# A change to a kernel

A Trainium2 kernel in raw Bass. Each change is traced through the code before it is run; then its result is given, and at the end why.

## The inputs

From the reference program:

~~~python
kernel_name = 'mk_rec_standalone_d1_rec_r8_9eeb9f'
~~~

The reference program's inputs, by name, type and shape:

~~~text
r_dx: float32 [512, 13]
r_sx: int32 [512, 26]
L0_rec_emb_table: float32 [26, 12500, 64]
L0_rec_att_w_W: float32 [64, 64]
L0_rec_att_w_b: float32 [64]
L0_rec_att_d_W: float32 [64, 1]
L0_rec_att_d_b: float32 [1]
L0_rec_bn_gamma: float32 [77]
L0_rec_bn_beta: float32 [77]
L0_rec_w1: float32 [77, 256]
L0_rec_b1: float32 [256]
L0_rec_w2: float32 [256, 128]
L0_rec_b2: float32 [128]
L0_rec_w3: float32 [128, 64]
L0_rec_b3: float32 [64]
L0_rec_wf: float32 [64, 1]
L0_rec_bf: float32 [1]
~~~

## The kernel

This version passes the check below.

~~~python
import concourse.bass as bass
from concourse import mybir
from contextlib import ExitStack
F32 = mybir.dt.float32
F32R = mybir.dt.float32r
I32 = mybir.dt.int32
ALU = mybir.AluOpType
ACT = mybir.ActivationFunctionType
AX = mybir.AxisListType
B, F, V, D, A, ND = 512, 26, 12500, 64, 64, 13
H1, H2, H3 = 256, 128, 64
FEA = D + ND
EPS = 1e-5
H, C, K, T = 2, 4, 16, 4
BH = B // H
Q = 32
NDELTA = F // 2 - 1
NFULL = NDELTA * F
NPAIR = F * (F - 1) // 2
FW = F + NDELTA
U = K // 2
OPENING = 2
RING = 4
NB = 4
KB = K // NB
SPLIT = (4, 6, 8, 10, 12, 14)
NP2 = NPAIR + NPAIR % 2
assert T * K * H * C == B and C * Q == 128 and H * D == 128 and NFULL + F // 2 == NPAIR
def afm_kernel(nc, dx, sx, table, att_w, att_wb, att_d, att_db, gamma, beta,
               w1, b1, w2, b2, w3, b3, wf, bf, out):
    with ExitStack() as ctx:
        def sb(name, shape, dt=F32):
            return ctx.enter_context(nc.sbuf_tensor(name, shape, dt))
        def ps(name, shape):
            return ctx.enter_context(nc.psum_tensor(name, shape, F32))
        def sem(name):
            return ctx.enter_context(nc.semaphore(name))
        ident = sb("ident", [128, 128])
        att_w_diag = sb("att_w_diag", [128, 128])
        att_bias = sb("att_bias", [128, 1])
        att_d_slide = sb("att_d_slide", [128, 2 * (K - 1) + Q])
        score_bias = sb("score_bias", [128, 1])
        w1_sb = sb("w1_sb", [FEA, H1])
        w2_sb = sb("w2_sb", [128, H1 // 128, H2])
        w3_sb = sb("w3_sb", [H2, H3])
        wf_sb = sb("wf_sb", [H3, 1])
        b1_sb = sb("b1_sb", [128, H1 // 128])
        b2_sb = sb("b2_sb", [H2, 1])
        b3_sb = sb("b3_sb", [H3, 1])
        bf_sb = sb("bf_sb", [1, 1])
        gamma_sb = sb("gamma_sb", [FEA, 1])
        beta_sb = sb("beta_sb", [FEA, 1])
        eps_sb = sb("eps_sb", [FEA, 1])
        dx_rows = sb("dx_rows", [128, T, FEA])
        sx_raw = sb("sx_raw", [128, C, F], I32)
        field_base = sb("field_base", [128, F], I32)
        sx_wrap = sb("sx_wrap", [128, C, F])
        sx_pos = sb("sx_pos", [128, C, F])
        sx_clip = sb("sx_clip", [128, C, F])
        rows_f = sb("rows_f", [128, C, Q])
        rows_all = sb("rows_all", [128, 128], I32)
        rows_now = sb("rows_now", [128, K * H], I32)
        emb = sb("emb", [128, K, H, D])
        emb_keep = sb("emb_keep", [128, K, H, D])
        emb_t = sb("emb_t", [128, T * K, C, FW])
        prod = sb("prod", [128, RING, C, NPAIR])
        hid = sb("hid", [128, RING, C, NPAIR])
        att_w_high = sb("att_w_high", [128, 128], F32R)
        att_w_low = sb("att_w_low", [128, 128], F32R)
        prod_high = sb("prod_high", [128, 2, C, NP2], F32R)
        prod_low = sb("prod_low", [128, 2, C, NP2], F32R)
        neg_max = sb("neg_max", [128, 2])
        expd = sb("expd", [128, NPAIR])
        denom = sb("denom", [128, 2])
        att_skew = sb("att_skew", [128, F, FW])
        att_compact = sb("att_compact", [128, F, Q])
        att_diag = sb("att_diag", [128, Q, C, F])
        pooled_i = sb("pooled_i", [128, 2, KB * C, F])
        pooled = sb("pooled", [128, T * K * C])
        feat = sb("feat", [FEA, B])
        bn_raw = sb("bn_raw", [FEA, T * H, 6])
        bn_mv = sb("bn_mv", [FEA, 2])
        bn_tmp = sb("bn_tmp", [FEA, 5])
        feat_n = sb("feat_n", [FEA, B])
        h1 = sb("h1", [128, H1 // 128, B])
        h2 = sb("h2", [H2, B])
        h3 = sb("h3", [H3, B])
        prob = sb("prob", [1, B])
        credit = sb("credit", [1, 3])
        z_ps = ps("z_ps", [128, C, 512])
        s_ps = ps("s_ps", [128, 512])
        tr_ps = ps("tr_ps", [128, 512])
        g_ps = ps("g_ps", [128, 512])
        x_ps = ps("x_ps", [128, 512])
        l2_ps, l3_ps = (g_ps, tr_ps), (x_ps, s_ps)
        sx_loaded = sem("sx_loaded")
        consts_made = sem("consts_made")
        zeros_made = sem("zeros_made")
        att_loaded = sem("att_loaded")
        dense_loaded = sem("dense_loaded")
        rows_step = sem("rows_step")
        rows_turned = sem("rows_turned")
        rows_ready = sem("rows_ready")
        rows_here = sem("rows_here")
        gathered = [sem(f"gathered{u}") for u in range(U)]
        kept = [sem(f"kept{u}") for u in range(U)]
        first_gathered = [sem(f"first_gathered{u}") for u in range(OPENING)]
        first_turned = sem("first_turned")
        first_emb_t_ready = sem("first_emb_t_ready")
        turned = sem("turned")
        emb_t_ready = sem("emb_t_ready")
        prod_ready = sem("prod_ready")
        w_split = sem("w_split")
        high_ready = sem("high_ready")
        low_ready = sem("low_ready")
        z_ready = sem("z_ready")
        hid_ready = sem("hid_ready")
        scored = sem("scored")
        max_step = sem("max_step")
        exp_done = sem("exp_done")
        inv_done = sem("inv_done")
        skew_done = sem("skew_done")
        fold_done = sem("fold_done")
        diag_ready = sem("diag_ready")
        compact_ready = sem("compact_ready")
        spread_ready = sem("spread_ready")
        g_ready = sem("g_ready")
        g_used = sem("g_used")
        pooled_done = sem("pooled_done")
        dx_turned = sem("dx_turned")
        feat_ready = sem("feat_ready")
        stats_done = sem("stats_done")
        bn_step = sem("bn_step")
        neg_mean = sem("neg_mean")
        std_done = sem("std_done")
        feat_n_ready = [sem(f"feat_n_ready{h}") for h in range(H)]
        l1_done = [sem(f"l1_done{h}") for h in range(H)]
        h1_ready = [[sem(f"h1_ready{h}{m}") for m in range(H1 // 128)] for h in range(H)]
        l2_done = [sem(f"l2_done{h}") for h in range(H)]
        h2_ready = [sem(f"h2_ready{h}") for h in range(H)]
        l3_done = [sem(f"l3_done{h}") for h in range(H)]
        h3_ready = [sem(f"h3_ready{h}") for h in range(H)]
        logit_done = [sem(f"logit_done{h}") for h in range(H)]
        prob_ready = sem("prob_ready")
        stored = sem("stored")
        POOL_ROUNDS, LAST_POOL_ROUNDS, OWN_POOL_ROUNDS = [6, 8, 10, 12], [5, 6, 7, 8], [15]
        PART_ROUNDS = K // 2
        PART_BATCHES = NB // 2
        HIGH_AHEAD = 3
        OWN_EXP, OWN_MAX = 2, 4
        WARM_GATHER, WARM_PRODUCT, WARM_SOFTMAX, WARM_NORM = 10, 5, 16, 10
        N_ATT, N_DENSE = 16 * 7, 16 * 13
        def landed(t, u):
            return (t + 1) * 64 - 32 if u < OPENING else (t + 1) * 64
        def blocks(engine, body):
            body(0, True, False)
            with engine.Fori(1, T - 1) as t:
                body(t, False, False)
            body(T - 1, False, True)
        def spread_diagonal(engine, c, copy):
            engine.wait_ge(compact_ready, 1)
            quad, rows = slice(Q * c, Q * (c + 1)), slice(PART_ROUNDS * H, Q)
            copy(att_diag[quad, rows, c, :].rearrange("p m i -> p i m"),
                 att_compact[quad, :, rows]).then_inc(spread_ready, 1)
        block = ctx.enter_context(nc.Block())
        @block.sync
        def _(sp):
            sp.dma_start(sx_raw[:, :, :], sx.rearrange("(g c) f -> g c f", c=C)).then_inc(sx_loaded, 16)
            sp.wait_ge(zeros_made, 2)
            for h in range(H):
                p = h * D
                sp.dma_start(att_w_diag[p:p + D, h * A:(h + 1) * A], att_w).then_inc(att_loaded, 16)
                sp.dma_start(att_d_slide[p:p + D, 2 * (K - 1) + h:2 * (K - 1) + h + 1],
                             att_d).then_inc(att_loaded, 16)
                sp.dma_start(att_bias[p:p + D, :], att_wb.rearrange("(a n) -> a n", n=1)).then_inc(att_loaded, 16)
            sp.dma_start(score_bias[:, :], att_db.partition_broadcast(128)).then_inc(att_loaded, 16)
            sp.dma_start(w1_sb[:, :], w1).then_inc(dense_loaded, 16)
            sp.dma_start(w2_sb[:, :, :], w2.rearrange("(m p) n -> p m n", p=128)).then_inc(dense_loaded, 16)
            sp.dma_start(w3_sb[:, :], w3).then_inc(dense_loaded, 16)
            sp.dma_start(wf_sb[:, :], wf).then_inc(dense_loaded, 16)
            for m in range(H1 // 128):
                sp.dma_start(b1_sb[:, m:m + 1],
                             b1[m * 128:(m + 1) * 128].rearrange("(p n) -> p n", n=1)).then_inc(dense_loaded, 16)
            sp.dma_start(b2_sb[:, :], b2.rearrange("(p n) -> p n", n=1)).then_inc(dense_loaded, 16)
            sp.dma_start(b3_sb[:, :], b3.rearrange("(p n) -> p n", n=1)).then_inc(dense_loaded, 16)
            sp.dma_start(bf_sb[:, :], bf.rearrange("(p n) -> p n", n=1)).then_inc(dense_loaded, 16)
            sp.dma_start(gamma_sb[:, :], gamma.rearrange("(p n) -> p n", n=1)).then_inc(dense_loaded, 16)
            sp.dma_start(beta_sb[:, :], beta.rearrange("(p n) -> p n", n=1)).then_inc(dense_loaded, 16)
            sp.wait_ge(zeros_made, 3)
            for hh in range(2):
                sp.dma_start(dx_rows[:, 2 * hh:2 * hh + 2, D:FEA],
                             dx.rearrange("(t p) n -> p t n", p=128)[:, 2 * hh:2 * hh + 2, :]).then_inc(dense_loaded, 16)
            def body(t, first, last):
                for u in range(U):
                    if first:
                        sp.wait_ge(turned, u + 1)
                    else:
                        sp.wait_ge(g_ready, (t - 1) * NB + (u // (U // NB) + 1))
                    if last:
                        sp.wait_ge(turned, t * U + (u + 1))
                    sp.dma_start(emb_keep[:, 2 * u:2 * u + 2, :, :],
                                 emb[:, 2 * u:2 * u + 2, :, :]).then_inc(kept[u], 16)
            blocks(sp, body)
            sp.wait_ge(prob_ready, H)
            sp.dma_start(out.rearrange("(a n) -> a n", a=1), prob[:, :]).then_inc(stored, 16)
            sp.wait_ge(stored, 16)
        @block.gpsimd
        def _(pool):
            nc.gpsimd.iota(field_base[:, :], pattern=[[V, F]], base=0, channel_multiplier=0).then_inc(consts_made, 1)
            nc.gpsimd.memset(ident[:, :], 0.0).then_inc(consts_made, 1)
            nc.gpsimd.memset(eps_sb[:, :], EPS).then_inc(consts_made, 1)
            pool.wait_ge(consts_made, 3)
            nc.gpsimd.affine_select(out=ident[:, :], in_=ident[:, :], compare_op=ALU.not_equal, fill=1.0,
                                    base=0, pattern=[[-1, 128]], channel_multiplier=1).then_inc(consts_made, 1)
            def body(t, first, last):
                if first:
                    pool.wait_ge(rows_ready, 1)
                else:
                    for u in range(U):
                        pool.wait_ge(gathered[u], landed(t - 1, u))
                    pool.wait_ge(rows_ready, 2)
                    pool.wait_ge(kept[0], t * 16)
                    nc.gpsimd.tensor_copy(rows_now[:, :], rows_all[:, bass.ds(t * (K * H), K * H)]).then_inc(rows_here, 16)
                    pool.wait_ge(rows_ready, 2)
                    pool.wait_ge(rows_here, t * 16)
                for k in range(K):
                    u = k // 2
                    if not first and k % 2 == 0 and k > 0:
                        pool.wait_ge(rows_ready, 2)
                        pool.wait_ge(kept[u], t * 16)
                    for h in range(H):
                        nc.gpsimd.indirect_dma_start(
                            emb[:, k, h, :], None, table.rearrange("f v d -> (f v) d"),
                            bass.IndirectOffsetOnAxis(ap=rows_now[:, k * H + h:k * H + h + 1], axis=0),
                        ).then_inc(first_gathered[u] if first and k % 2 == 0 and u < OPENING else gathered[u], 16)
            blocks(pool, body)
        @block.tensor
        def _(pe):
            def turn(t, u):
                pe.wait_ge(gathered[u], landed(t, u))
                pe.wait_ge(emb_t_ready, (t * U + u) * 2)
                for j in range(2):
                    last = nc.tensor.transpose(tr_ps[:, j * 128:(j + 1) * 128],
                                               emb[:, 2 * u + j, :, :].rearrange("p h d -> p (h d)"), ident[:, :])
                last.then_inc(turned, 1)
            def turn_first(u):
                pe.wait_ge(first_gathered[u], 32)
                if u > 0:
                    pe.wait_ge(first_emb_t_ready, u * 2)
                nc.tensor.transpose(x_ps[:, 0:128], emb[:, 2 * u, :, :].rearrange("p h d -> p (h d)"),
                                    ident[:, :]).then_inc(first_turned, 1)
            def turn_second(u):
                pe.wait_ge(gathered[u], landed(0, u))
                if u > 0:
                    pe.wait_ge(emb_t_ready, u * 2)
                nc.tensor.transpose(tr_ps[:, 128:256], emb[:, 2 * u + 1, :, :].rearrange("p h d -> p (h d)"),
                                    ident[:, :]).then_inc(turned, 1)
            def hidden(t, k):
                n = t * K + k
                if k in SPLIT:
                    pe.wait_ge(low_ready, t * len(SPLIT) + (SPLIT.index(k) + 1))
                    slot = SPLIT.index(k) % 2
                else:
                    pe.wait_ge(prod_ready, (n + 1) * 2)
                for c in range(C):
                    if c % 2 == 0 and not (isinstance(t, int) and t * K + k == 0):
                        pe.wait_ge(hid_ready, n * 2 + (c // 2 - 1))
                    if k in SPLIT:
                        high, low = prod_high[:, slot, c, :], prod_low[:, slot, c, :]
                        nc.tensor.matmul(z_ps[:, c, 0:NP2], att_w_low[:, :], high, start=True, stop=False)
                        nc.tensor.matmul(z_ps[:, c, 0:NP2], att_w_high[:, :], low, start=False, stop=False)
                        mm = nc.tensor.matmul(z_ps[:, c, 0:NP2], att_w_high[:, :], high, start=False, stop=True)
                    else:
                        mm = nc.tensor.matmul(z_ps[:, c, 0:NPAIR], att_w_diag[:, :], prod[:, k % RING, c, :],
                                              start=True, stop=True)
                    if c % 2 == 1:
                        mm.then_inc(z_ready, 1)
            def scores(t, k):
                n = t * K + k
                pe.wait_ge(hid_ready, (n + 1) * 2)
                if k == 0 and not (isinstance(t, int) and t == 0):
                    pe.wait_ge(exp_done, t)
                parts = isinstance(t, int) and t == T - 1
                if parts and k == PART_ROUNDS:
                    pe.wait_ge(feat_ready, 2)
                for c in range(C):
                    mm = nc.tensor.matmul((x_ps if parts and k >= PART_ROUNDS else s_ps)[Q * c:Q * (c + 1), 0:NPAIR],
                                          att_d_slide[:, 2 * (K - 1 - k):2 * (K - 1 - k) + Q],
                                          hid[:, k % RING, c, :],
                                          start=(k == 0 or (parts and k == PART_ROUNDS)),
                                          stop=(k == K - 1 or (parts and k == PART_ROUNDS - 1)))
                mm.then_inc(scored, 1)
            def pool_batch(t, q, bank):
                if bank is not g_ps:
                    pe.wait_ge(spread_ready, C)
                elif q == 0:
                    pe.wait_ge(diag_ready, (t + 1) * C)
                for u in range(q * (U // NB), (q + 1) * (U // NB)):
                    pe.wait_ge(kept[u], (t + 1) * 16)
                if bank is g_ps:
                    pe.wait_ge(g_used, t * NB + (q + 2))
                for j in range(KB):
                    k = q * KB + j
                    for h in range(H):
                        mm = nc.tensor.matmul(bank[D * h:D * (h + 1), j * C * F:(j + 1) * C * F],
                                              emb_keep[:, k, h, :],
                                              att_diag[:, k * H + h, :, :].rearrange("p c i -> p (c i)"),
                                              start=True, stop=True)
                mm.then_inc(g_ready, 1)
            def turn_dx():
                pe.wait_ge(dense_loaded, N_DENSE)
                pe.wait_ge(first_emb_t_ready, OPENING * 2)
                for t in range(T):
                    mm = nc.tensor.transpose(x_ps[0:FEA, t * 128:(t + 1) * 128], dx_rows[:, t, :], ident[:, :])
                mm.then_inc(dx_turned, 1)
            def keep_warm(n, bank):
                for _ in range(n):
                    nc.tensor.matmul(bank[:, 0:128], ident[:, :], ident[:, :], start=True, stop=True)
            pe.wait_ge(consts_made, 4)
            pe.wait_ge(rows_step, 5)
            nc.tensor.transpose(x_ps[:, 0:128], rows_f[:, :, :].rearrange("p c j -> p (c j)"),
                                ident[:, :]).then_inc(rows_turned, 1)
            keep_warm(WARM_GATHER, g_ps)
            pe.wait_ge(rows_ready, 2)
            turn_first(0)
            keep_warm(WARM_PRODUCT, g_ps)
            turn_second(0)
            pe.wait_ge(att_loaded, N_ATT)
            def body(t, first, last):
                for k in range(K):
                    hidden(t, k)
                    if first and k in (0, 1):
                        turn_first(1) if k == 0 else turn_second(1)
                    elif k % 2 == 1:
                        u = (k + 1) // 2 + 1
                        if first and k == 3:
                            pass
                        elif u < U:
                            turn(t, u)
                        elif not last:
                            turn(t + 1, u - U)
                    elif k > 0:
                        scores(t, k - 2)
                        scores(t, k - 1)
                        if first and k <= 4:
                            turn(0, k // 2 + 1)
                    elif not first:
                        scores(t - 1, K - 2)
                        scores(t - 1, K - 1)
                    pool_rounds = LAST_POOL_ROUNDS if last else POOL_ROUNDS
                    if not first and k in pool_rounds:
                        pool_batch(t - 1, pool_rounds.index(k), g_ps)
                    if last and k in OWN_POOL_ROUNDS:
                        pool_batch(t, OWN_POOL_ROUNDS.index(k), g_ps)
                    if first and k == K // 2:
                        turn_dx()
            blocks(pe, body)
            scores(T - 1, K - 2)
            scores(T - 1, K - 1)
            pe.wait_ge(emb_t_ready, T * U * 2)
            for q in range(len(OWN_POOL_ROUNDS), PART_BATCHES):
                pool_batch(T - 1, q, g_ps)
            keep_warm(WARM_SOFTMAX, tr_ps)
            for q in range(PART_BATCHES, NB):
                pool_batch(T - 1, q, z_ps[:, q, :])
            keep_warm(WARM_NORM, tr_ps)
            for h in range(H):
                pe.wait_ge(feat_n_ready[h], 1)
                for m in range(H1 // 128):
                    nc.tensor.matmul(z_ps[:, 2 * h + m, 0:BH], w1_sb[:, m * 128:(m + 1) * 128],
                                     feat_n[:, h * BH:(h + 1) * BH], start=True, stop=True).then_inc(l1_done[h], 1)
            for h in range(H):
                for m in range(H1 // 128):
                    pe.wait_ge(h1_ready[h][m], 1)
                    mm = nc.tensor.matmul(l2_ps[h][:, 0:BH], w2_sb[:, m, :], h1[:, m, h * BH:(h + 1) * BH],
                                          start=(m == 0), stop=(m == H1 // 128 - 1))
                mm.then_inc(l2_done[h], 1)
            for h in range(H):
                pe.wait_ge(h2_ready[h], 1)
                nc.tensor.matmul(l3_ps[h][0:H3, 0:BH], w3_sb[:, :], h2[:, h * BH:(h + 1) * BH],
                                 start=True, stop=True).then_inc(l3_done[h], 1)
            for h in range(H):
                pe.wait_ge(h3_ready[h], 1)
                nc.tensor.matmul(z_ps[0:1, h, 0:BH], wf_sb[:, :], h3[:, h * BH:(h + 1) * BH],
                                 start=True, stop=True).then_inc(logit_done[h], 1)
        @block.scalar
        def _(act):
            def exponentials(s, bank):
                act.wait_ge(max_step, (s + 1) * 2)
                act.wait_ge(skew_done, s * 2 + 2)
                nc.scalar.activation(expd[:, :], bank[:, 0:NPAIR], ACT.Exp, bias=neg_max[:, 1:2], scale=1.0,
                                     accum_out=denom[:, 0:1]).then_inc(exp_done, 1)
            def high_part(t, k):
                act.wait_ge(prod_ready, (t * K + (k + 1)) * 2)
                nc.scalar.copy(prod_high[:, SPLIT.index(k) % 2, :, 0:NPAIR], prod[:, k % RING, :, :]).then_inc(high_ready, 1)
            nc.scalar.preload_act_table(ACT.Exp)
            def body(t, first, last):
                if first:
                    act.wait_ge(att_loaded, N_ATT)
                for k in range(K):
                    n = t * K + k
                    if not (first and k < RING):
                        act.wait_ge(scored, n - (RING - 1))
                    for half in range(2):
                        act.wait_ge(z_ready, n * 2 + (half + 1))
                        nc.scalar.activation(hid[:, k % RING, 2 * half:2 * half + 2, :],
                                             z_ps[:, 2 * half:2 * half + 2, 0:NPAIR], ACT.Relu,
                                             bias=att_bias[:, :], scale=1.0).then_inc(hid_ready, 1)
                        if not first and k == 1 and half == 0:
                            exponentials(t - 1, s_ps)
                        if last and k == PART_ROUNDS + OWN_EXP and half == 0:
                            exponentials(t, s_ps)
                    if k + HIGH_AHEAD in SPLIT:
                        high_part(t, k + HIGH_AHEAD)
            blocks(act, body)
            exponentials(T, x_ps)
            spread_diagonal(act, C - 1, nc.scalar.copy)
            act.wait_ge(bn_step, 1)
            nc.scalar.activation(bn_tmp[:, 0:1], bn_mv[:, 1:2], ACT.Sqrt, bias=eps_sb[:, :], scale=1.0).then_inc(std_done, 1)
            nc.scalar.preload_act_table(ACT.Sigmoid)
            def relu_bias(dst, src, bias, ready):
                nc.scalar.activation(dst, src, ACT.Relu, bias=bias, scale=1.0).then_inc(ready, 1)
            for h in range(H):
                act.wait_ge(l1_done[h], 1)
                relu_bias(h1[:, 0, h * BH:(h + 1) * BH], z_ps[:, 2 * h, 0:BH], b1_sb[:, 0:1], h1_ready[h][0])
            act.wait_ge(l2_done[1], 1)
            relu_bias(h2[:, BH:B], l2_ps[1][:, 0:BH], b2_sb[:, :], h2_ready[1])
            act.wait_ge(l3_done[1], 1)
            relu_bias(h3[:, BH:B], l3_ps[1][0:H3, 0:BH], b3_sb[:, :], h3_ready[1])
            for h in range(H):
                act.wait_ge(logit_done[h], 1)
                nc.scalar.activation(prob[:, :].rearrange("a (n h c) -> a h n c", h=H, c=C)[:, h],
                                     z_ps[0:1, h, 0:BH].rearrange("a (n c) -> a n c", c=C), ACT.Sigmoid,
                                     bias=bf_sb[:, :], scale=1.0).then_inc(prob_ready, 1)
        @block.vector
        def _(dve):
            for i, credited in enumerate((g_used, skew_done, pooled_done)):
                nc.vector.memset(credit[:, i:i + 1], 0.0).then_inc(credited, 2)
            for tile in (att_w_diag[:, :], att_d_slide[:, :], dx_rows[:, :, 0:D], att_skew[:, :, :]):
                nc.vector.memset(tile, 0.0).then_inc(zeros_made, 1)
            dve.wait_ge(sx_loaded, 16)
            dve.wait_ge(consts_made, 1)
            nc.vector.tensor_scalar(sx_wrap[:, :, :], sx_raw[:, :, :], 0.0, float(V), ALU.is_lt, ALU.mult).then_inc(rows_step, 1)
            dve.wait_ge(rows_step, 1)
            nc.vector.tensor_tensor(sx_pos[:, :, :], sx_raw[:, :, :], sx_wrap[:, :, :], ALU.add).then_inc(rows_step, 1)
            dve.wait_ge(rows_step, 2)
            nc.vector.tensor_scalar(sx_clip[:, :, :], sx_pos[:, :, :], 0.0, float(V - 1), ALU.max, ALU.min).then_inc(rows_step, 1)
            dve.wait_ge(rows_step, 3)
            base = field_base[:, :].rearrange("p (a f) -> p a f", a=1)
            nc.vector.tensor_tensor(rows_f[:, :, 0:F], sx_clip[:, :, :], base.broadcast_to([128, C, F]),
                                    ALU.add).then_inc(rows_step, 1)
            nc.vector.tensor_tensor(rows_f[:, :, F:Q], sx_clip[:, :, 0:Q - F],
                                    base[:, :, 0:Q - F].broadcast_to([128, C, Q - F]), ALU.add).then_inc(rows_step, 1)
            dve.wait_ge(rows_turned, 1)
            nc.vector.tensor_copy(rows_now[:, :], x_ps[:, 0:K * H]).then_inc(rows_ready, 1)
            nc.vector.tensor_copy(rows_all[:, :], x_ps[:, 0:128]).then_inc(rows_ready, 1)
            def spread_first(u):
                dve.wait_ge(first_turned, u + 1)
                src = x_ps[:, 0:128].rearrange("p (c j) -> p c j", j=Q)
                nc.vector.tensor_copy(emb_t[:, 2 * u, :, 0:Q], src).then_inc(first_emb_t_ready, 1)
                nc.vector.tensor_copy(emb_t[:, 2 * u, :, Q:FW], src[:, :, Q - F:FW - F]).then_inc(first_emb_t_ready, 1)
            def spread(t, u, opening=False):
                dve.wait_ge(turned, t * U + (u + 1))
                n, lo = (1, 1) if opening else (2, 0)
                src = tr_ps[:, lo * 128:2 * 128].rearrange("p (x j) -> p x j", j=Q)
                dst = emb_t[:, bass.ds(t * K + 2 * u + lo, n), :, :].rearrange("p n c j -> p (n c) j")
                nc.vector.tensor_copy(dst[:, :, 0:Q], src).then_inc(emb_t_ready, 1)
                nc.vector.tensor_copy(dst[:, :, Q:FW], src[:, :, Q - F:FW - F]).then_inc(emb_t_ready, 1)
            def products(t, k):
                n = t * K + k
                opening = isinstance(t, int) and t == 0 and k < 2 * OPENING
                if opening and k % 2 == 0:
                    dve.wait_ge(first_emb_t_ready, k + 2)
                elif opening or k % 2 == 0:
                    dve.wait_ge(emb_t_ready, (t * U + (k // 2 + 1)) * 2)
                if not (isinstance(t, int) and t * K + k < RING):
                    dve.wait_ge(z_ready, (n - (RING - 1)) * 2)
                e = emb_t[:, bass.ds(n, 1), :, :].rearrange("p n c j -> p (n c) j")
                row = list(e.ap)
                part, step_c = row[0], row[1]
                left = bass.AP(e.tensor, e.offset, [part, step_c, [0, NDELTA], [1, F]])
                right = bass.AP(e.tensor, e.offset + 1, [part, step_c, [1, NDELTA], [1, F]])
                slot = prod[:, k % RING, :, :]
                nc.vector.tensor_tensor(slot[:, :, 0:NFULL].rearrange("p c (s i) -> p c s i", i=F), left, right,
                                        ALU.mult).then_inc(prod_ready, 1)
                nc.vector.tensor_tensor(slot[:, :, NFULL:NPAIR], e[:, :, 0:F // 2], e[:, :, F // 2:F],
                                        ALU.mult).then_inc(prod_ready, 1)
            def split_weights():
                dve.wait_ge(att_loaded, N_ATT)
                nc.vector.tensor_copy(att_w_high[:, :], att_w_diag[:, :]).then_inc(w_split, 1)
                for part in (prod_high, prod_low):
                    nc.vector.memset(part[:, :, :, NPAIR:NP2].bitcast(F32), 0.0).then_inc(w_split, 1)
                dve.wait_ge(w_split, 1)
                nc.vector.tensor_tensor(att_w_low[:, :], att_w_diag[:, :], att_w_high[:, :], ALU.subtract).then_inc(w_split, 1)
            def low_part(t, k):
                i = SPLIT.index(k)
                dve.wait_ge(high_ready, t * len(SPLIT) + (i + 1))
                nc.vector.tensor_tensor(prod_low[:, i % 2, :, 0:NPAIR], prod[:, k % RING, :, :],
                                        prod_high[:, i % 2, :, 0:NPAIR], ALU.subtract).then_inc(low_ready, 1)
            def maxima(s, rounds, bank):
                dve.wait_ge(scored, rounds)
                nc.vector.tensor_reduce(neg_max[:, 0:1], bank[:, 0:NPAIR], AX.X, ALU.max, negate=True).then_inc(max_step, 1)
                dve.wait_ge(max_step, s * 2 + 1)
                nc.vector.scalar_tensor_tensor(out=neg_max[:, 1:2], in0=neg_max[:, 0:1], scalar=score_bias[:, :],
                                               in1=score_bias[:, :], op0=ALU.subtract, op1=ALU.add).then_inc(max_step, 1)
            def weights(s):
                dve.wait_ge(exp_done, s + 1)
                nc.vector.reciprocal(denom[:, 1:2], denom[:, 0:1]).then_inc(inv_done, 1)
                dve.wait_ge(inv_done, s + 1)
                base = att_skew[:, :, :]
                part = list(base.ap)[0]
                full = bass.AP(base.tensor, base.offset + 1, [part, [1, NDELTA], [FW + 1, F]])
                half = bass.AP(base.tensor, base.offset + F // 2, [part, [FW + 1, F // 2]])
                nc.vector.tensor_scalar(full, expd[:, 0:NFULL].rearrange("p (s i) -> p s i", i=F),
                                        denom[:, 1:2], None, ALU.mult).then_inc(skew_done, 1)
                nc.vector.tensor_scalar(half, expd[:, NFULL:NPAIR], denom[:, 1:2], None, ALU.mult).then_inc(skew_done, 1)
                dve.wait_ge(skew_done, (s + 1) * 2 + 2)
                lo = Q - NDELTA
                nc.vector.tensor_copy(att_skew[:, lo:F, Q - F:FW - F], att_skew[:, lo:F, Q:FW]).then_inc(fold_done, 1)
            def diagonal(s, c):
                if c == 0:
                    dve.wait_ge(fold_done, s + 1)
                    dve.wait_ge(g_used, s * NB + 2)
                quad = slice(Q * c, Q * (c + 1))
                nc.vector.transpose(att_diag[quad, :, c, :].rearrange("p m i -> p i m"),
                                    att_skew[quad, :, 0:Q]).then_inc(diag_ready, 1)
            def pooling(t, q, bank):
                dve.wait_ge(g_ready, t * NB + (q + 1))
                dve.wait_ge(pooled_done, t * NB + (q + 1))
                e = emb_t[:, bass.ds(t * K + q * KB, KB), :, 0:F].rearrange("p n c j -> p (n c) j")
                nc.vector.tensor_tensor(pooled_i[:, q % 2, :, :], bank[:, 0:KB * C * F].rearrange("p (x i) -> p x i", i=F), e,
                                        ALU.mult).then_inc(g_used, 1)
                dve.wait_ge(g_used, t * NB + (q + 3))
                nc.vector.tensor_reduce(pooled[:, bass.ds(t * (K * C) + q * (KB * C), KB * C)], pooled_i[:, q % 2, :, :],
                                        AX.X, ALU.add).then_inc(pooled_done, 1)
            def statistics(t):
                dve.wait_ge(pooled_done, (t + 1) * NB + 2)
                cols = bass.ds(t * (K * C), K * C)
                for h in range(H):
                    nc.vector.tensor_copy(feat_h[0:D, h, cols], pooled[h * D:(h + 1) * D, cols]).then_inc(feat_ready, 1)
                dve.wait_ge(feat_ready, (t + 1) * H + 2)
                for h in range(H):
                    last = nc.vector.bn_stats(bn_raw[:, bass.ds(t * H + h, 1), :].rearrange("p a s -> p (a s)"), feat_h[:, h, cols])
                    last.then_inc(stats_done, 1)
            feat_h = feat[:, :].rearrange("p (h n) -> p h n", h=H)
            def body(t, first, last):
                pool_rounds = LAST_POOL_ROUNDS if last else POOL_ROUNDS
                for k in range(K):
                    if first and k < 2 * OPENING:
                        if k % 2 == 0:
                            spread_first(k // 2)
                        else:
                            spread(t, k // 2, opening=True)
                    elif k % 2 == 0:
                        spread(t, k // 2)
                    products(t, k)
                    if k - 1 in SPLIT:
                        low_part(t, k - 1)
                    if first:
                        if k == 2:
                            split_weights()
                        if k == K // 2:
                            nc.vector.memset(att_diag[:, :, :, :], 0.0).then_inc(zeros_made, 1)
                        elif k == K // 2 + 2:
                            dve.wait_ge(dx_turned, 1)
                            nc.vector.tensor_copy(feat[D:FEA, :].rearrange("p (h n c) -> p h n c", h=H, c=C),
                                                  x_ps[D:FEA, :].rearrange("p (n h c) -> p h n c", h=H, c=C)).then_inc(feat_ready, 2)
                        continue
                    if k == 3:
                        maxima(t - 1, t * K, s_ps)
                        weights(t - 1)
                    elif k in (4, 5):
                        diagonal(t - 1, 2 * (k - 4))
                        diagonal(t - 1, 2 * (k - 4) + 1)
                    elif last and k == PART_ROUNDS + OWN_MAX:
                        maxima(t, t * K + PART_ROUNDS, s_ps)
                        weights(t)
                    elif last and k in (K - 3, K - 2):
                        diagonal(t, 2 * (k - K + 3))
                        diagonal(t, 2 * (k - K + 3) + 1)
                    elif k - 2 in pool_rounds:
                        pooling(t - 1, pool_rounds.index(k - 2), g_ps)
                        if k - 2 == pool_rounds[-1] and not last:
                            statistics(t - 1)
            blocks(dve, body)
            statistics(T - 2)
            for q in range(len(OWN_POOL_ROUNDS)):
                pooling(T - 1, q, g_ps)
            maxima(T, T * K, x_ps)
            dve.wait_ge(diag_ready, T * C)
            weights(T)
            dve.wait_ge(fold_done, T + 1)
            nc.vector.transpose(att_compact[:, :, :], att_skew[:, :, 0:Q]).then_inc(compact_ready, 1)
            for c in range(C - 1):
                spread_diagonal(dve, c, nc.vector.tensor_copy)
            for q in range(len(OWN_POOL_ROUNDS), NB):
                pooling(T - 1, q, g_ps if q < PART_BATCHES else z_ps[:, q, :])
            statistics(T - 1)
            dve.wait_ge(stats_done, T * H)
            nc.vector.bn_aggr(bn_mv[:, :], bn_raw[:, :, :].rearrange("p t s -> p (t s)")).then_inc(bn_step, 1)
            dve.wait_ge(std_done, 1)
            dve.wait_ge(dense_loaded, N_DENSE)
            nc.vector.reciprocal(bn_tmp[:, 1:2], bn_tmp[:, 0:1]).then_inc(bn_step, 1)
            dve.wait_ge(bn_step, 2)
            nc.vector.tensor_tensor(bn_tmp[:, 2:3], bn_tmp[:, 1:2], gamma_sb[:, :], ALU.mult).then_inc(bn_step, 1)
            nc.vector.tensor_scalar(bn_tmp[:, 3:4], bn_mv[:, 0:1], -1.0, None, ALU.mult).then_inc(neg_mean, 1)
            dve.wait_ge(neg_mean, 1)
            dve.wait_ge(bn_step, 3)
            nc.vector.scalar_tensor_tensor(out=bn_tmp[:, 4:5], in0=bn_tmp[:, 2:3], scalar=bn_tmp[:, 3:4],
                                           in1=beta_sb[:, :], op0=ALU.mult, op1=ALU.add).then_inc(bn_step, 1)
            dve.wait_ge(bn_step, 4)
            for h in range(H):
                nc.vector.tensor_scalar(feat_n[:, h * BH:(h + 1) * BH], feat[:, h * BH:(h + 1) * BH], bn_tmp[:, 2:3],
                                        bn_tmp[:, 4:5], ALU.mult, ALU.add).then_inc(feat_n_ready[h], 1)
            def relu_bias(dst, src, bias, ready):
                nc.vector.tensor_scalar(dst, src, bias, 0.0, ALU.add, ALU.max).then_inc(ready, 1)
            for h in range(H):
                dve.wait_ge(l1_done[h], 2)
                relu_bias(h1[:, 1, h * BH:(h + 1) * BH], z_ps[:, 2 * h + 1, 0:BH], b1_sb[:, 1:2], h1_ready[h][1])
            dve.wait_ge(l2_done[0], 1)
            relu_bias(h2[:, 0:BH], l2_ps[0][:, 0:BH], b2_sb[:, :], h2_ready[0])
            dve.wait_ge(l3_done[0], 1)
            relu_bias(h3[:, 0:BH], l3_ps[0][0:H3, 0:BH], b3_sb[:, :], h3_ready[0])
_INS = ['r_dx', 'r_sx', 'L0_rec_emb_table', 'L0_rec_att_w_W', 'L0_rec_att_w_b', 'L0_rec_att_d_W',
        'L0_rec_att_d_b', 'L0_rec_bn_gamma', 'L0_rec_bn_beta', 'L0_rec_w1', 'L0_rec_b1', 'L0_rec_w2',
        'L0_rec_b2', 'L0_rec_w3', 'L0_rec_b3', 'L0_rec_wf', 'L0_rec_bf']
def kernel(**inputs):
    import numpy as np
    import concourse.bacc as bacc
    from concourse.bass_utils import run_bass_kernel_spmd
    nc = bacc.Bacc("TRN2", target_bir_lowering=False, num_devices=1)
    arrays, args = {}, []
    for name in _INS:
        a = np.ascontiguousarray(inputs[name])
        arrays[f"in_{name}"] = a
        args.append(nc.dram_tensor(f"in_{name}", a.shape, mybir.dt.from_np(a.dtype), kind="ExternalInput").ap())
    args.append(nc.dram_tensor("out_prob", (B,), F32, kind="ExternalOutput").ap())
    afm_kernel(nc, *args)
    r = run_bass_kernel_spmd(nc, [arrays], core_ids=[0])
    return r.results[0]["out_prob"]
~~~

## The check

Each version is built for the chip and then run in the instruction-level simulator with its race detector on. The run must end, and the outputs must be finite and agree with the reference within bounds. A version can fail by a data race, a semaphore race, a deadlock, NaN or inf, wrong values, a read of memory that it has not written, or a refusal by the build. The simulator fills memory that was never written with NaN and refuses most reads of bytes that still belong to an earlier tile.

## Change 1, to the kernel above

~~~diff
--- before.py
+++ after.py
@@ -23,7 +23,7 @@
 RING = 4
 NB = 4
 KB = K // NB
-SPLIT = (4, 6, 8, 10, 12, 14)
+SPLIT = (5, 7, 9, 11, 13, 14)
 NP2 = NPAIR + NPAIR % 2
 assert T * K * H * C == B and C * Q == 128 and H * D == 128 and NFULL + F // 2 == NPAIR
 def afm_kernel(nc, dx, sx, table, att_w, att_wb, att_d, att_db, gamma, beta,
@@ -146,10 +146,15 @@
         POOL_ROUNDS, LAST_POOL_ROUNDS, OWN_POOL_ROUNDS = [6, 8, 10, 12], [5, 6, 7, 8], [15]
         PART_ROUNDS = K // 2
         PART_BATCHES = NB // 2
-        HIGH_AHEAD = 3
+        HIGH_AHEAD = 2
         OWN_EXP, OWN_MAX = 2, 4
         WARM_GATHER, WARM_PRODUCT, WARM_SOFTMAX, WARM_NORM = 10, 5, 16, 10
         N_ATT, N_DENSE = 16 * 7, 16 * 13
+        TURNS = {2 * u - 5: u for u in range(3, U + 3)}
+        FIRST_TURNS = {2: 2, 4: 3, 5: 4, 6: 5, 8: 6, 9: 7, 11: 8, 13: 9, 15: 10}
+        def to_turn(k, first, last):
+            unit = (FIRST_TURNS if first else TURNS).get(k)
+            return None if unit is None or (last and unit >= U) else divmod(unit, U)
         def landed(t, u):
             return (t + 1) * 64 - 32 if u < OPENING else (t + 1) * 64
         def blocks(engine, body):
@@ -331,22 +336,15 @@
                     hidden(t, k)
                     if first and k in (0, 1):
                         turn_first(1) if k == 0 else turn_second(1)
-                    elif k % 2 == 1:
-                        u = (k + 1) // 2 + 1
-                        if first and k == 3:
-                            pass
-                        elif u < U:
-                            turn(t, u)
-                        elif not last:
-                            turn(t + 1, u - U)
-                    elif k > 0:
+                    if k % 2 == 0 and k > 0:
                         scores(t, k - 2)
                         scores(t, k - 1)
-                        if first and k <= 4:
-                            turn(0, k // 2 + 1)
-                    elif not first:
+                    elif k == 0 and not first:
                         scores(t - 1, K - 2)
                         scores(t - 1, K - 1)
+                    unit = to_turn(k, first, last)
+                    if unit:
+                        turn(t + unit[0], unit[1])
                     pool_rounds = LAST_POOL_ROUNDS if last else POOL_ROUNDS
                     if not first and k in pool_rounds:
                         pool_batch(t - 1, pool_rounds.index(k), g_ps)
@@ -390,6 +388,12 @@
                 act.wait_ge(skew_done, s * 2 + 2)
                 nc.scalar.activation(expd[:, :], bank[:, 0:NPAIR], ACT.Exp, bias=neg_max[:, 1:2], scale=1.0,
                                      accum_out=denom[:, 0:1]).then_inc(exp_done, 1)
+            def spread(t, u):
+                act.wait_ge(turned, t * U + (u + 1))
+                src = tr_ps[:, 0:2 * 128].rearrange("p (x j) -> p x j", j=Q)
+                dst = emb_t[:, bass.ds(t * K + 2 * u, 2), :, :].rearrange("p n c j -> p (n c) j")
+                nc.scalar.copy(dst[:, :, 0:Q], src).then_inc(emb_t_ready, 1)
+                nc.scalar.copy(dst[:, :, Q:FW], src[:, :, Q - F:FW - F]).then_inc(emb_t_ready, 1)
             def high_part(t, k):
                 act.wait_ge(prod_ready, (t * K + (k + 1)) * 2)
                 nc.scalar.copy(prod_high[:, SPLIT.index(k) % 2, :, 0:NPAIR], prod[:, k % RING, :, :]).then_inc(high_ready, 1)
@@ -410,6 +414,9 @@
                             exponentials(t - 1, s_ps)
                         if last and k == PART_ROUNDS + OWN_EXP and half == 0:
                             exponentials(t, s_ps)
+                    unit = to_turn(k, first, last)
+                    if unit:
+                        spread(t + unit[0], unit[1])
                     if k + HIGH_AHEAD in SPLIT:
                         high_part(t, k + HIGH_AHEAD)
             blocks(act, body)
@@ -459,13 +466,11 @@
                 src = x_ps[:, 0:128].rearrange("p (c j) -> p c j", j=Q)
                 nc.vector.tensor_copy(emb_t[:, 2 * u, :, 0:Q], src).then_inc(first_emb_t_ready, 1)
                 nc.vector.tensor_copy(emb_t[:, 2 * u, :, Q:FW], src[:, :, Q - F:FW - F]).then_inc(first_emb_t_ready, 1)
-            def spread(t, u, opening=False):
-                dve.wait_ge(turned, t * U + (u + 1))
-                n, lo = (1, 1) if opening else (2, 0)
-                src = tr_ps[:, lo * 128:2 * 128].rearrange("p (x j) -> p x j", j=Q)
-                dst = emb_t[:, bass.ds(t * K + 2 * u + lo, n), :, :].rearrange("p n c j -> p (n c) j")
-                nc.vector.tensor_copy(dst[:, :, 0:Q], src).then_inc(emb_t_ready, 1)
-                nc.vector.tensor_copy(dst[:, :, Q:FW], src[:, :, Q - F:FW - F]).then_inc(emb_t_ready, 1)
+            def spread_second(u):
+                dve.wait_ge(turned, u + 1)
+                src = tr_ps[:, 128:256].rearrange("p (c j) -> p c j", j=Q)
+                nc.vector.tensor_copy(emb_t[:, 2 * u + 1, :, 0:Q], src).then_inc(emb_t_ready, 1)
+                nc.vector.tensor_copy(emb_t[:, 2 * u + 1, :, Q:FW], src[:, :, Q - F:FW - F]).then_inc(emb_t_ready, 1)
             def products(t, k):
                 n = t * K + k
                 opening = isinstance(t, int) and t == 0 and k < 2 * OPENING
@@ -547,12 +552,7 @@
                 pool_rounds = LAST_POOL_ROUNDS if last else POOL_ROUNDS
                 for k in range(K):
                     if first and k < 2 * OPENING:
-                        if k % 2 == 0:
-                            spread_first(k // 2)
-                        else:
-                            spread(t, k // 2, opening=True)
-                    elif k % 2 == 0:
-                        spread(t, k // 2)
+                        spread_first(k // 2) if k % 2 == 0 else spread_second(k // 2)
                     products(t, k)
                     if k - 1 in SPLIT:
                         low_part(t, k - 1)
~~~

### Trace

1. The hunks in order.
 - `SPLIT` becomes (5, 7, 9, 11, 13, 14), still six entries. It governs `prod_high`, `prod_low`, `high_ready` and `low_ready`.
 - `HIGH_AHEAD` becomes 2. `TURNS`, `FIRST_TURNS` and `to_turn` are new.
 - The PE body takes its `turn` calls from `to_turn` (`tr_ps`, `turned`).
 - ACT gains `spread(t, u)`: `tr_ps` to `emb_t`, with two increments of `emb_t_ready`. It is called after the two halves of a round.
 - DVE keeps `spread_first` and gets `spread_second` for units 0 and 1. Its general `spread` is removed.

2. Schedule tables, with U = 8. `TURNS` is {1:3, 3:4, 5:5, 7:6, 9:7, 11:8, 13:9, 15:10}. In a middle tile, units 0, 1 and 2 of t+1 turn at rounds 11, 13 and 15, and units 3 to 7 of t turn at 1 to 9. The first tile opens with units 0 and 1, then runs 2 to 7 at rounds 2, 4, 5, 6, 8, 9 and 8 to 10 at 11, 13, 15. The last tile drops units of 8 and above. Every tile therefore gets each unit once, in order. `divmod(8, 8)` is (1, 0), a non-empty tuple, so `if unit:` keeps it.

3. Does any reader lose a wait with DVE's `spread`? The removed wait was `dve.wait_ge(turned, ...)`, guarding `tr_ps`. ACT now has `act.wait_ge(turned, t * U + (u + 1))`. DVE still runs `dve.wait_ge(emb_t_ready, (t * U + (k // 2 + 1)) * 2)` at each even k from 4 on, which covers both rounds of the unit. Opening rounds 1 and 3 wait for 2 and 4. `pooling` reads `emb_t` slots that earlier `products` waits already covered. `emb_t` has T*K slots and none is reused.

4. Can two engines increment `emb_t_ready` in an unordered way? DVE makes 1 to 4. ACT's first pair belongs to unit 2 and follows `turned` = 3. That PE transpose sits behind `pe.wait_ge(emb_t_ready, (t * U + u) * 2)`, here 4. The two groups are ordered through PE. The same wait keeps a new transpose from `tr_ps` until both ACT copies are complete. DVE's last read of the bank is before value 4, so no bank is shared at once. At the end `pe.wait_ge(emb_t_ready, T * U * 2)` still precedes `keep_warm(WARM_SOFTMAX, tr_ps)`.

5. New operands: `nc.scalar.copy` reads fp32 from PSUM and writes fp32 to SBUF, both permitted to ScalarE. The destination is partition-first with the shapes DVE used: 8 groups of 32 and 8 groups of `FW - Q` = 6. The shipped table sets carry copy as a filler function, so Exp is not displaced by it. Nothing illegal appears.

6. Do earlier transposes outrun the gathers? Turn (t+1, 2) at round 15 needs `gathered[2]` for t+1. GpSimd needs `kept[2]` at (t+1)*16. For middle t, SP issues that copy after `g_ready` (t-1)*4+2, which PE gives at round 8. For t = 0 it needs `turned` 3, given at round 2. Units 0 and 1 need round 6's batch, before rounds 11 and 13. No cycle there.

7. Is SP's copy of `emb` still behind the gather in middle tiles, where it waits only on `g_ready`? Units 6 and 7 belong to batch 3 at round 12, and their turns are at rounds 7 and 9, behind `gathered`. Units 4 and 5 turn at 3 and 5, before round 10. The last tile also waits on `turned`. The order holds.

8. First-tile progress. PE round 2 turns unit 2 after value 4, made by DVE in round 3 from `turned` 2 (PE round 1). ACT round 2 spreads it. ACT round 3 then does `high_part(5)`, needing `products(5)`, whose waits are `emb_t_ready` 6 and `z_ready` 4: both met. PE round 5 needs unit 3 from ACT round 4, and round 6 needs unit 4 from ACT round 5, where the spread precedes `high_part(7)`. `products(14)` needs unit 7, spread at ACT round 9, before `high_part(14)` at round 12. `turn_dx` at PE round 8 meets DVE round 10 after `low_part(9)`.

9. Tile boundary. ACT round 1 blocks in `exponentials(t - 1, s_ps)` until DVE round 3. DVE must first pass `products(0)` and `products(2)`, which need units 0 and 1 of this tile: those were spread by ACT at rounds 11 and 13 of the previous tile. `products(3)` needs only the previous tile's `z_ready`. It advances.

10. Last tile. ACT round 10 blocks in `exponentials(t, s_ps)` until `maxima` in DVE round 12. Before that DVE runs `products(12)` (unit 6, ACT round 7; `z_ready` through round 8) and `low_part(11)`, whose high half ACT made in round 9. So the cycle stays open. Could the pool batches at PE rounds 5 to 8 lock with the new split rounds? `hidden(5)` needs `low_part(5)` in DVE round 6, before pooling 0 in round 7. `hidden(7)` needs `low_part(7)`, issued in DVE round 8 ahead of pooling 1. Pooling 2 in round 9 needs PE round 7, and batch 3 at PE round 8 needs pooling 2. ACT's `high_part(9)` needs `products(9)`, ahead of pooling 2. All advance. `hidden(13)` and `hidden(14)` take `low_part` from DVE rounds 14 and 15; batch 0 of the own tile at PE round 15 needs the diagonals of rounds 13 and 14.

11. Slots of the split buffers: 5, 9, 13 use 0, and 7, 11, 14 use 1. `high_part(14)` runs in ACT round 12 after `z_ready` for round 12, so `hidden(11)` has finished with slot 1. `high_part(13)` in round 11 follows `hidden(9)`. `low_part` waits on the matching `high_ready`, inheriting that order. Across tiles, `high_part(5)` in round 3 follows `hidden(14)` and `hidden(13)`. The counts t*6 + i + 1 match issue order.

12. The `prod` ring: `products(n)` waits for `z_ready` of round n-4. For a split round that matmul followed `low_ready`, which followed the ACT copy, so neither reader is overwritten. The values are the same split arithmetic on other rounds, six of sixteen as before.

13. No fault was found. The riskiest new access is ACT's read of `tr_ps` with DVE later reading its `emb_t`; it is closed by PE's `emb_t_ready` wait in `turn` and DVE's `emb_t_ready` wait in `products`. The forecast is a pass, with residual risk in the long wait chains of the last tile.

Verdict before the run: it passes the check (chance of passing: 88 in 100).

### Result

The version passed the check.

## Why change 1 passed

A near version deadlocked:

~~~text
DeadlockException: Deadlock detected!
simulate(): machine quiescent with 10 timeline(s) still parked — deadlock:
  Core 0: DVE waits for ACT, ACT waits for DVE.
  The program has branches, so an instruction said to be still to come may never run.
  Core 0: DVE is stuck at I-2441 (EventSemaphore, just before kernel.py:489): emb_t_ready (Sem130) is 4 and must be >= 6. ACT I-1763 (TensorCopy, kernel.py:395) would add 1, but comes 1 instruction after I-1761, where ACT is stuck; 43 more instructions would add to it.
[cut]
~~~

From that version to this one:

~~~diff
--- before.py
+++ after.py
@@ -147,5 +147,5 @@
         PART_ROUNDS = K // 2
         PART_BATCHES = NB // 2
-        HIGH_AHEAD, HIGH_HALF = 3, 1
+        HIGH_AHEAD = 2
         OWN_EXP, OWN_MAX = 2, 4
         WARM_GATHER, WARM_PRODUCT, WARM_SOFTMAX, WARM_NORM = 10, 5, 16, 10
@@ -415,9 +415,9 @@
                         if last and k == PART_ROUNDS + OWN_EXP and half == 0:
                             exponentials(t, s_ps)
-                        if half == HIGH_HALF and k + HIGH_AHEAD in SPLIT:
-                            high_part(t, k + HIGH_AHEAD)
                     unit = to_turn(k, first, last)
                     if unit:
                         spread(t + unit[0], unit[1])
+                    if k + HIGH_AHEAD in SPLIT:
+                        high_part(t, k + HIGH_AHEAD)
             blocks(act, body)
             exponentials(T, x_ps)
~~~

The weakest place is ACT's new double duty: it spreads units into `emb_t`, which `products` needs, and it copies high parts, which need `products`. ACT's stream runs in order, so a high part placed ahead of the spread it depends on closes a cycle. That rule comes from the code's waits and the message.

The near version, with `HIGH_AHEAD, HIGH_HALF = 3, 1`, called `high_part` inside the half loop, ahead of `spread`. In the first tile's round 2, 2 + 3 = 5 is in `SPLIT`, so `high_part(0, 5)` waits for `prod_ready` 12. DVE reaches `products(0, 4)`, which waits for `emb_t_ready` 6: "emb_t_ready (Sem130) is 4 and must be >= 6". The missing two increments are the copies of `spread(0, 2)`, which come later in the same ACT round. The message does not name the instruction at I-1761, but it says "ACT waits for DVE", and of ACT's waits in that round (`z_ready`, `prod_ready`, `turned`) only the high part's `prod_ready` is raised by DVE.

Here `spread` precedes `high_part`, and `HIGH_AHEAD = 2` moves `high_part(0, 5)` to round 3. ACT round 2 raises the count to 6, so nothing later in ACT's stream holds `products(5)` back when `high_part(0, 5)` waits for it. Either edit alone would likely break the cycle; not run. In the kernel before the change DVE did its own `spread`, so no increment of `emb_t_ready` was issued by ACT.

On a chip. No chip run of this version is shown, and a pass in the simulator leaves that open.

The trace in hindsight. The forecast was right. Step 8 decided it: it places ACT's spread of unit 2 in round 2, `high_part(5)` in round 3, and notes that in round 5 "the spread precedes `high_part(7)`". Those are the two properties that the near version lacked. Steps 9 and 10 rule out the other ACT–DVE cycles around `exponentials`. One detail of step 8 is false and harmless: `products(5)` has no `emb_t_ready` wait of its own, since its `k` is odd; the wait for 6 is in `products(4)`, ahead of it on DVE. Recounted: the unit tables, the `emb_t_ready` values 2, 4 and 6, `z_ready` 4 for `products(5)`, and the slots 0, 1, 0, 1, 0, 1 all agree with the code. The result settles in the simulator the doubt left in step 13 about the long wait chains of the last tile.

To carry over. When a copy that feeds a producer moves to an engine that also waits for that producer's output, check in each round that the copy is issued ahead of the dependent wait, starting with the first tile, where the lead is shortest.
